# A change to a kernel

A Trainium2 kernel in raw Bass. Each change is traced through the code before it is run; then its result is given, and at the end why.

## The inputs

From the reference program:

~~~python
kernel_name = 'mk_pixart_resid_d1_seqx_r4_2f8f26'
~~~

The reference program's inputs, by name, type and shape:

~~~text
x: float32 [2, 1024, 256]
ctx_1024: float32 [2, 154, 256]
condB_tau: float32 [2]
fside_BxS2_0: float32 [2, 154]
L0_xcond_Wq: float32 [256, 256]
L0_xcond_bq: float32 [256]
L0_xcond_Wk: float32 [256, 256]
L0_xcond_bk: float32 [256]
L0_xcond_Wv: float32 [256, 256]
L0_xcond_bv: float32 [256]
L0_xcond_Wo: float32 [256, 256]
L0_xcond_bo: float32 [256]
L0_ffn_router_w: float32 [256, 8]
L0_ffn_router_b: float32 [8]
L0_ffn_w1: float32 [8, 256, 2048]
L0_ffn_b1: float32 [8, 2048]
L0_ffn_w2: float32 [8, 1024, 256]
L0_ffn_b2: float32 [8, 256]
~~~

## The kernel

This version passes the check below. Parts that the changes do not touch are left out, as marked.

~~~python
from contextlib import ExitStack
import numpy as np
import concourse.bass as bass
from concourse import mybir
ALU = mybir.AluOpType
ACT = mybir.ActivationFunctionType
AX_X = mybir.AxisListType.X
F32 = mybir.dt.float32
BF16 = mybir.dt.bfloat16
I32 = mybir.dt.int32
U32 = mybir.dt.uint32
P = 128
# ... lines 13 to 18 left out
EXPERTS, HIDDEN = 8, 1024
# ... lines 20 to 31 left out
WHOLE_TILES = 13
MIXED_TILES = 5
SLOT_TILES = WHOLE_TILES + MIXED_TILES
MIXED_AT = (3, 6, 9, 12, 15)
WHOLE_SLOTS = P * WHOLE_TILES
MIXED_PIECES = MIXED_TILES * PIECES
QUARTERS = 4
HQ = HIDDEN // QUARTERS
KH = HQ // P
HIDDEN_BLOCKS = 2 * KH
# ... lines 42 to 52 left out
EXPERT_W = KD * 2 * HQ + KH * DIM
# ... lines 54 to 72 left out
ROUND_PIECE = 1.5 * 2.0 ** 28
MAX_TILES = TOKENS // P
ARGMAX_AT = {0: (CHUNKS_LAST, 2), 1: (CHUNKS_LAST, 6)}
RANK_AT = {0: (CHUNKS_LAST, 3), 1: (CHUNKS_LAST, 7)}
PLACE_AT = {0: (CHUNKS_LAST, 4), 1: (CHUNKS_LAST, 8)}
def constants():
    p = np.arange(P)
    parts = {
        "ident": np.eye(P),
        "rest_rows": ((p[:, None] // 32 == np.arange(4)[None, :]) & (p[:, None] % 32 < REST)) * 1.0,
        "upper": (p[:, None] < p[None, :]) * 1.0,
        "minus_lane": np.tile(-p, (P, 1)),
        "first_expert": np.tile(EXPERTS - np.arange(EXPERTS), (P, 1)),
        "room_rounded": np.tile(ROUND_AT + P * p, (P, 1)),
        "token_number": P * np.arange(TILES)[None, :] + p[:, None] + 1,
        "slot_start": np.tile(P * np.arange(WHOLE_TILES), (P, 1)),
        "piece_start": np.tile(PIECE * np.arange(MIXED_PIECES), (P, 1)),
        "piece_back": np.tile((PIECE * (np.arange(MIXED_PIECES)[None, :] - np.arange(PIECES)[:, None])).reshape(1, -1), (P, 1)),
        "piece_lane": np.tile(PIECE * np.arange(PIECES), (P, 1)),
        "mixed_slot": P * np.arange(MIXED_TILES)[None, :] + p[:, None],
        "room_start": np.tile(TOKENS * np.arange(EXPERTS), (P, 1)),
        "of_expert": (p[:, None] // MAX_TILES == np.arange(EXPERTS)[None, :]) * 1.0,
        "within_room": P * (p % MAX_TILES)[:, None] * np.array([1, -1, 1, -1])[None, :],
        "one16": np.ones((P, 2 * EXPERTS)),
        "spare_row": 1 + TOKENS + np.stack([np.tile(p[:, None], (1, SLOT_TILES)),
                                            P * np.arange(SLOT_TILES)[None, :] + p[:, None]], axis=1).reshape(P, -1),
    }
    at, spans = 0, {}
    for name, a in parts.items():
        spans[name] = (at, at + a.shape[1])
        at += a.shape[1]
    return np.concatenate([np.asarray(a, np.float32) for a in parts.values()], axis=1), spans
CONSTANTS, SPANS = constants()
FIRST_CONSTANTS = SPANS["rest_rows"][1]
def build(nc, x, ctx_t, tau, delta, wq, bq, wk, bk, wv, bv, wo, bo, rw, rb, weights, b1, b2, const, ones, minus_ones, out,
          q_parts, k_parts, d_parts, rows):
    ctx = ExitStack()
    early = ExitStack()
    with ctx:
        def sb(name, shape, dt=F32, stack=ctx):
            return stack.enter_context(nc.sbuf_tensor(name, shape, dt))
        def bank(name):
            return ctx.enter_context(nc.psum_tensor(name, [P, BANK], F32))
        def sem(name):
            return ctx.enter_context(nc.semaphore(name))
        consts = sb("consts", [P, CONSTANTS.shape[1]])
        slot_row = sb("slot_row", [P, 2, SLOT_TILES], U32)
        bias_row = sb("bias_row", [P, QUARTERS, MIXED_TILES], U32)
        tile_expert = sb("tile_expert", [1, WHOLE_TILES + MIXED_PIECES], I32)
        b1_t = sb("b1_t", [P, P])
        def const_of(name):
            return consts[:, SPANS[name][0]:SPANS[name][1]]
        ident = const_of("ident")
# ... lines 126 to 131 stand in the diff
        xn_t = sb("xn_t", [P, KD, CHUNK], stack=early)
        q_split = sb("q_split", [P, 2, KD, 3, CHUNK], BF16, early)
        k_stack = sb("k_stack", [P, BATCH, HEADS, CTX_PAD], BF16, early)
        wq_by_digit = sb("wq_by_digit", [P, KD, DIM], stack=early)
        minus_ident_b = sb("minus_ident_b", [P, P], BF16, early)
        row_max = sb("row_max", [P, 2, KD, TPC, HALF], stack=early)
        max_rest = sb("max_rest", [P, KD, TPC, HALF], stack=early)
        max_split = sb("max_split", [P, KD, TPC, 3, HALF], BF16, early)
        max_t = sb("max_t", [P, KD, CHUNK], BF16, early)
        v_main = sb("v_main", [P, BATCH, HEADS, 32], stack=early)
        v_rest = sb("v_rest", [P, BATCH, GROUPS, 4, 32], stack=early)
        x_sb = sb("x_sb", [P, TILES, DIM], stack=early)
        row_buf = sb("row_buf", [P, TPC, 2 * DIM], stack=early)
        bo_sb = sb("bo_sb", [P, DIM], stack=early)
        wo_sb = sb("wo_sb", [P, KD, DIM], stack=early)
        rw_sb = sb("rw_sb", [P, KD, EXPERTS], stack=early)
        rb_sb = sb("rb_sb", [P, EXPERTS], stack=early)
        bq_sb = sb("bq_sb", [P, KD], stack=early)
        bk_sb = sb("bk_sb", [P, KD], stack=early)
        bv_sb = sb("bv_sb", [P, DIM], stack=early)
        tau_sb = sb("tau_sb", [P, BATCH], stack=early)
        stats1 = sb("stats1", [P, TILES, 6], stack=early)
        mv1 = sb("mv1", [P, TILES, 2], stack=early)
        var1 = sb("var1", [P, TILES], stack=early)
        rstd1 = sb("rstd1", [P, TILES], stack=early)
        stats2 = sb("stats2", [P, TILES, 6], stack=early)
        mv2 = sb("mv2", [P, TILES, 2], stack=early)
        var2 = sb("var2", [P, TILES], stack=early)
        rstd2 = sb("rstd2", [P, TILES], stack=early)
        sigmoid_of = sb("sigmoid_of", [P, 1], stack=early)
        minus_half = sb("minus_half", [P, TPC], stack=early)
        logits = sb("logits", [P, TILES, EXPERTS], stack=early)
        upper_b = sb("upper_b", [P, P], BF16, early)
        ones_b = sb("ones_b", [P, P], BF16, early)
        setup = early.enter_context(ExitStack())
        q_rest = sb("q_rest", [P, KD, CHUNK], stack=setup)
        wq_sb = sb("wq_sb", [P, KD, DIM], stack=setup)
        wk_sb = sb("wk_sb", [P, KD, DIM], stack=setup)
        wk_by_digit = sb("wk_by_digit", [P, KD, DIM], stack=setup)
        wv_sb = sb("wv_sb", [P, KD, DIM], stack=setup)
        v_tmp = sb("v_tmp", [P, BATCH, 2, DIM], stack=setup)
        ctx_sb = sb("ctx_sb", [P, KD, BATCH, CTX_PAD], stack=setup)
        k_full = sb("k_full", [P, BATCH, KD, CTX_PAD], stack=setup)
        k_rest = sb("k_rest", [P, BATCH, KD, CTX_PAD], stack=setup)
        k_split = sb("k_split", [P, BATCH, KD, 3, CTX_PAD], BF16, setup)
        delta_sb = sb("delta_sb", [BATCH, CTX], stack=setup)
        delta_rest = sb("delta_rest", [BATCH, CTX], stack=setup)
        delta_split = sb("delta_split", [BATCH, 3, CTX], BF16, setup)
        setup.close()
        probs = sb("probs", [P, PROBS, CHUNK], stack=early)
        attn_t = sb("attn_t", [P, 2, GROUPS, CHUNK], stack=early)
        inverse = sb("inverse", [P, TPC, HEADS], stack=early)
        attn = sb("attn", [P, TPC, DIM], stack=early)
        attn_nt = sb("attn_nt", [P, TPC, KD, P], stack=early)
        x2n_t = sb("x2n_t", [P, TPC, KD, P], stack=early)
        best = sb("best", [P, TILES], stack=early)
        key = sb("key", [P, TPC, EXPERTS], stack=early)
        onehot_b = sb("onehot_b", [P, TILES, EXPERTS], BF16, early)
        before = sb("before", [P, CHUNKS, EXPERTS], BF16, early)
        chunk_count = sb("chunk_count", [P, EXPERTS], stack=early)
        place = sb("place", [P, TPC, EXPERTS], stack=early)
        slot = sb("slot", [P, TILES], stack=early)
        room = sb("room", [P, TILES], stack=early)
        slot_lane = sb("slot_lane", [P, TILES], stack=early)
        room_hot = sb("room_hot", [P, TILES, P], stack=early)
        token_at = sb("token_at", [P, TILES, P], stack=early)
        first_tokens = sb("first_tokens", [P, P], stack=early)
        room_tokens = sb("room_tokens", [P, P], stack=early)
        rounded = sb("rounded", [P, EXPERTS], stack=early)
        full = sb("full", [P, EXPERTS], stack=early)
        nearly = sb("nearly", [P, EXPERTS], stack=early)
        wanted = sb("wanted", [P, 2 * EXPERTS], stack=early)
        wanted_sum = sb("wanted_sum", [P, 2 * EXPERTS + 1], stack=early)
        given_sum = sb("given_sum", [P, 2 * EXPERTS + 1], stack=early)
        given = sb("given", [P, 2 * EXPERTS], stack=early)
        short = sb("short", [P, EXPERTS], stack=early)
        in_pieces = sb("in_pieces", [P, EXPERTS], stack=early)
        whole_end = sb("whole_end", [P, EXPERTS], stack=early)
        pieces_end = sb("pieces_end", [P, EXPERTS], stack=early)
        pieces_first = sb("pieces_first", [P, EXPERTS], stack=early)
        plan = sb("plan", [P, 4, EXPERTS], stack=early)
        room_plan = sb("room_plan", [P, 4], stack=early)
        room_at = sb("room_at", [P, 4], stack=early)
        room_whole = sb("room_whole", [P, 2], stack=early)
        room_to_slot = sb("room_to_slot", [P, WHOLE_TILES], stack=early)
        lane_used = sb("lane_used", [P, PIECES], stack=early)
        lane_to_piece = sb("lane_to_piece", [P, PIECES, MIXED_PIECES], stack=early)
        unused = sb("unused", [P, SLOT_TILES], stack=early)
        spare = sb("spare", [P, 2, SLOT_TILES], stack=early)
        whole_ended = sb("whole_ended", [1, WHOLE_TILES, EXPERTS], stack=early)
        piece_ended = sb("piece_ended", [1, MIXED_PIECES, EXPERTS], stack=early)
        expert_f = sb("expert_f", [1, WHOLE_TILES + MIXED_PIECES], stack=early)
        mixed_ended = sb("mixed_ended", [P, MIXED_TILES, EXPERTS], stack=early)
        mixed_expert = sb("mixed_expert", [P, MIXED_TILES], stack=early)
        early.close()
        w_sb = sb("w_sb", [P, 2 * EXPERTS, EXPERT_W])
        b2_sb = sb("b2_sb", [P, EXPERTS, DIM])
        slot_in = sb("slot_in", [P, GATHERS, 2 * DIM])
        w1_now = sb("w1_now", [P, 2, KD, 2 * HQ])
        hidden = sb("hidden", [P, HIDDEN_BLOCKS, P])
        gate = sb("gate", [P, 2, KH, P])
        act_ut = sb("act_ut", [P, RING, KH, P])
        y_acc = sb("y_acc", [P, SLOT_TILES, DIM])
        slot_xt = sb("slot_xt", [P, SLOT_TILES, KD, P])
        bias_in = sb("bias_in", [P, 3, 2 * HQ])
        b2_in = sb("b2_in", [P, 2, DIM])
        mixed_u = sb("mixed_u", [P, HQ])
        mixed_ut = sb("mixed_ut", [P, KH, P])
        piece_w1 = sb("piece_w1", [P, PIECES, KD * 2 * HQ])
        piece_w2 = sb("piece_w2", [P, PIECES, KH * DIM])
        b1_rows = nc.dram_tensor("b1_rows", (QUARTERS * EXPERTS, 2 * HQ), F32).ap()
        banks = [bank(f"bank{n}") for n in range(8)]
        score_ps, st_ps, o_ps, work_ps = banks[0:2], banks[2:4], banks[4:6], banks[6:8]
        h_ps, y_ps, xin_ps = banks[0:3], banks[3:6], banks[6:8]
        s_ident = sem("s_ident")
        s_consts = sem("s_consts")
        s_k_bias = sem("s_k_bias")
        s_q_bias = sem("s_q_bias")
        s_x = [sem(f"s_x{c}") for c in range(CHUNKS)]
        s_q_weights = sem("s_q_weights")
        s_k_inputs = sem("s_k_inputs")
        s_v_inputs = sem("s_v_inputs")
        s_out_weights = sem("s_out_weights")
        s_delta = sem("s_delta")
        s_b1 = sem("s_b1")
        s_b2 = sem("s_b2")
        b1_stored = sem("b1_stored")
        b1_turned = sem("b1_turned")
        b1_copied = sem("b1_copied")
        s_quarter = [sem(f"s_quarter{q}") for q in range(QUARTERS)]
        d_stored = sem("d_stored")
        ones_first = sem("ones_first")
        ones_loaded = sem("ones_loaded")
        minus_loaded = sem("minus_loaded")
        k_loaded = [sem(f"k_loaded{b}") for b in range(BATCH)]
        first_q_loaded = [sem(f"first_q_loaded{m}") for m in range(KD)]
        q_loaded = [sem(f"q_loaded{c}") for c in range(CHUNKS)]
        rows_stored = [sem(f"rows_stored{n}") for n in range(TPC)]
        zeros_stored = sem("zeros_stored")
        gathered = [sem(f"gathered{n}") for n in range(GATHERS)]
        s_out = sem("s_out")
        warm_ready = sem("warm_ready")
        pool_ready = sem("pool_ready")
        dve_step = sem("dve_step")
        pool_step = sem("pool_step")
        k_ready = sem("k_ready")
        k_split_done = sem("k_split_done")
        d_split_done = sem("d_split_done")
        v_ready = sem("v_ready")
        v_copied = sem("v_copied")
        v_biased = sem("v_biased")
        v_done = sem("v_done")
        ident_ready = sem("ident_ready")
        ln1_stats = sem("ln1_stats")
        ln1_done = sem("ln1_done")
        xt_ready = sem("xt_ready")
        xt_copied = sem("xt_copied")
        q_ready = sem("q_ready")
        rstd1_done = sem("rstd1_done")
        rstd2_done = sem("rstd2_done")
        x_biased = sem("x_biased")
        o_copied = sem("o_copied")
        on_ready = sem("on_ready")
        o_turned = sem("o_turned")
        on_turned = sem("on_turned")
        on_copied = sem("on_copied")
        q_high = sem("q_high")
        q_rest_done = sem("q_rest_done")
        first_mid = sem("first_mid")
        first_low = sem("first_low")
        q_less = sem("q_less")
        q_mid = sem("q_mid")
        q_low = sem("q_low")
        wk_ready = sem("wk_ready")
        wq_ready = sem("wq_ready")
        k_full_done = sem("k_full_done")
        k1_step = sem("k1_step")
        minus_ready = sem("minus_ready")
        score_ready = sem("score_ready")
        max_done = sem("max_done")
        max_parts = sem("max_parts")
        mt_ready = sem("mt_ready")
        mt_copied = sem("mt_copied")
        max_loaded = [sem(f"max_loaded{m}") for m in range(KD)]
        s_bo = sem("s_bo")
        st_ready = sem("st_ready")
        probs_ready = sem("probs_ready")
        pv_done = sem("pv_done")
        proj_ready = sem("proj_ready")
        x2_done = sem("x2_done")
        ln2_stats = sem("ln2_stats")
        ln2_done = sem("ln2_done")
        x2t_ready = sem("x2t_ready")
        x2t_copied = sem("x2t_copied")
        logits_ready = sem("logits_ready")
        logits_done = sem("logits_done")
        onehot_done = sem("onehot_done")
        before_done = sem("before_done")
        rank_ready = sem("rank_ready")
        rank_read = sem("rank_read")
        hots_done = sem("hots_done")
        row_known = sem("row_known")
        last_hots = sem("last_hots")
        first_ready = sem("first_ready")
        first_copied = sem("first_copied")
        rest_ready = sem("rest_ready")
        rooms_done = sem("rooms_done")
# ... lines 339 to 344 stand in the diff
        h_ready = sem("h_ready")
        biased = sem("biased")
        gate_ready = sem("gate_ready")
        u_ready = sem("u_ready")
        w1_moved = sem("w1_moved")
        y_ready = sem("y_ready")
        y_added = sem("y_added")
        mixed_ready = sem("mixed_ready")
        w1_copied = sem("w1_copied")
        w1_copied_dve = sem("w1_copied_dve")
        w1_copied_pool = sem("w1_copied_pool")
        w2_copied = sem("w2_copied")
        ut_ready = sem("ut_ready")
        ut_copied = sem("ut_copied")
        bias_gathered = [sem(f"bias_gathered{n}") for n in range(3)]
        b2_gathered = [sem(f"b2_gathered{n}") for n in range(2)]
        block = ctx.enter_context(nc.Block())
        def stack_slot(c):
            return (c + 2) % 3
        def route_due(c, i, table):
            return [chunk for chunk, at in table.items() if (c, i) == at]
        def out_ps(t):
            n = t % TPC if t >= TILES - TPC else 0
            return (work_ps, score_ps, st_ps, o_ps)[n]
        def mixed(n):
            return n % SLOT_TILES in MIXED_AT
        def mixed_count(n):
            q, j = divmod(n, SLOT_TILES)
            return MIXED_TILES * q + sum(at <= j for at in MIXED_AT)
        def whole_count(n):
            return n + 1 - mixed_count(n)
        def tile_at(n):
            j = n % SLOT_TILES
            return WHOLE_TILES + MIXED_AT.index(j) if mixed(j) else whole_count(j) - 1
        def last_mixed(n):
            return max((i for i in range(n) if mixed(i)), default=None)
        def mixed_at(m):
            return m // MIXED_TILES * SLOT_TILES + MIXED_AT[m % MIXED_TILES]
        def whole_at(w):
            return [i for i in range(QUARTERS * SLOT_TILES) if not mixed(i)][w]
        def next_mixed(n):
            i = next((i for i in range(n + 1, QUARTERS * SLOT_TILES) if mixed(i)), None)
            back = -1 if last_mixed(n + 1) is None else last_mixed(n + 1)
            return (None, 0, 0) if mixed(n) or i is None else (i, n - back - 1, i - back - 1)
        def downs(n):
            first = [last_mixed(n)] if mixed(n) and last_mixed(n) is not None else []
            return first, [n - 2] if n >= 2 and not mixed(n - 2) else []
        steps_all = QUARTERS * SLOT_TILES
        down_order = sum((sum(downs(n), []) for n in range(steps_all)), [])
        down_order += [last_mixed(steps_all), steps_all - 2, steps_all - 1]
        def downs_before(n):
            return down_order.index(n)
        def act_pieces(n):
# ... lines 398 to 406 left out
        def w2_pieces(n, late):
# ... lines 408 to 410 left out
            last = mixed_count(back) == QUARTERS * MIXED_TILES
            places = ((0, False), (0, True), (1, False), (1, True)) if last else ((0, False), (0, True), (1, False), (2, False))
            return [(back, c) for c, place in enumerate(places) if place == (n - back, late)]
        def wait_gated(engine, n):
            if mixed(n):
                engine.wait_ge(mixed_ready, mixed_count(n))
            else:
                engine.wait_ge(u_ready, whole_count(n))
# ... lines 419 to 446 left out
        def _(sp):
# ... lines 448 to 515 left out
            sp.dma_start(b1_sb[:, :, :], b1.rearrange("p (e m) -> p e m", m=HIDDEN_BLOCKS)).then_inc(s_b1, 16)
# ... lines 517 to 543 left out
            for q in range(2, QUARTERS):
# ... lines 545 to 547 left out
        def _(pool):
# ... lines 549 to 644 left out
            def gather(j):
# ... lines 646 to 648 left out
                pool.indirect_dma_start(slot_in[:, j % GATHERS, :], None, rows,
                                        bass.IndirectOffsetOnAxis(slot_row[:, 0, tile_at(j):tile_at(j) + 1], 0)).then_inc(gathered[j % GATHERS], 16)
            def gather_bias(q, m):
# ... lines 652 to 654 left out
                pool.indirect_dma_start(bias_in[:, at % 3, :], None, b1_rows,
                                        bass.IndirectOffsetOnAxis(bias_row[:, q, m:m + 1], 0)).then_inc(bias_gathered[at % 3], 16)
            def gather_b2(m):
                if m >= 2:
                    pool.wait_ge(y_started, MIXED_AT[m - 2] + 1)
                pool.indirect_dma_start(b2_in[:, m % 2, :], None, b2.rearrange("(e n) -> e n", n=DIM),
                                        bass.IndirectOffsetOnAxis(bias_row[:, 0, m:m + 1], 0)).then_inc(b2_gathered[m % 2], 16)
            experts = [None] * MIXED_PIECES
            def copy_w1(n, c):
                at = PIECES * (tile_at(n) - WHOLE_TILES) + c
                q = n // SLOT_TILES
                if q == 1:
                    experts[at] = pool.value_load(tile_expert[0:1, WHOLE_TILES + at:WHOLE_TILES + at + 1], min_val=0, max_val=EXPERTS - 1)
                pool.wait_ge(s_quarter[q], 16 * EXPERTS)
                pool.wait_ge(h_ready, last_mixed(n) + 1)
                pool.tensor_copy(piece_w1[:, c, :], w_sb[:, bass.ds(q % 2 * EXPERTS + experts[at], 1),
                                                         0:KD * 2 * HQ].rearrange("p o n -> p (o n)")).then_inc(w1_copied_pool, 1)
            def start_y(j):
                pool.wait_ge(gathered[j % GATHERS], 16 * (j // GATHERS + 1))
                now = slot_in[:, j % GATHERS, :]
                at = tile_at(j)
                if mixed(j):
                    m = at - WHOLE_TILES
                    pool.wait_ge(b2_gathered[m % 2], 16 * (m // 2 + 1))
                    added = b2_in[:, m % 2, :]
                else:
                    expert = pool.value_load(tile_expert[0:1, at:at + 1], min_val=0, max_val=EXPERTS - 1)
                    added = b2_sb[:, bass.ds(expert, 1), :].rearrange("p o n -> p (o n)")
                pool.tensor_tensor(y_acc[:, at, :], now[:, DIM:2 * DIM], added, ALU.add).then_inc(y_started, 1)
            def store_out(j):
                pool.wait_ge(y_added, downs_before(SLOT_TILES * (QUARTERS - 1) + j) + 1)
                pool.indirect_dma_start(out, bass.IndirectOffsetOnAxis(slot_row[:, 1, tile_at(j):tile_at(j) + 1], 0), y_acc[:, tile_at(j), :],
# ... lines 687 to 700 left out
            last_quarter = SLOT_TILES * (QUARTERS - 1)
            left = [n - last_quarter for n in down_order if n >= last_quarter]
            for n in range(SLOT_TILES - 2, QUARTERS * SLOT_TILES):
                for i, c in pool_pieces(n):
                    copy_w1(i, c)
                if mixed(n + 2) and n + 2 >= SLOT_TILES and n + 2 < QUARTERS * SLOT_TILES:
# ... lines 707 to 715 left out
        def _(pe):
# ... lines 717 to 993 left out
            pe.wait_ge(s_b1, 16)
            pe.transpose(score_ps[1][:, 0:P], b1_sb[:, :, :].rearrange("p e m -> p (e m)"), ident).then_inc(b1_turned, 1)
# ... lines 996 to 999 left out
            pe.matmul(st_ps[0][:, 0:WHOLE_TILES], room_tokens[:, :], room_to_slot[:, :], start=True, stop=True)
            for c in range(PIECES):
                for lane in range(PIECES):
                    ins = pe.matmul(st_ps[0][PIECE * c:PIECE * (c + 1), WHOLE_TILES:SLOT_TILES],
# ... lines 1004 to 1007 left out
            experts = [None] * WHOLE_TILES
            def load_expert(n):
                experts[n] = pe.value_load(tile_expert[0:1, n:n + 1], min_val=0, max_val=EXPERTS - 1)
            def expert_weights(n, first, last):
                which = n // SLOT_TILES % 2 * EXPERTS + experts[tile_at(n)]
                return w_sb[:, bass.ds(which, 1), first:last].rearrange("p o n -> p (o n)")
# ... lines 1014 to 1022 left out
            def up(n):
# ... lines 1024 to 1026 left out
                elif n >= RING:
                    pe.wait_ge(u_ready, whole_count(n - RING))
                if j == 0:
                    pe.wait_ge(s_quarter[q], 16 * EXPERTS)
                if mixed(n):
# ... lines 1032 to 1037 left out
                    for c in range(PIECES):
                        for k in range(KD):
                            ins = pe.matmul(h_ps[j % RING][PIECE * c:PIECE * (c + 1), :],
                                            slot_xt[:, tile_at(n), k, PIECE * c:PIECE * (c + 1)],
                                            piece_w1[:, c, 2 * HQ * k:2 * HQ * (k + 1)], start=(k == 0), stop=(k == KD - 1))
                else:
                    pe.wait_ge(w1_moved, whole_count(n))
                    for m in range(HIDDEN_BLOCKS):
                        for k in range(KD):
                            ins = pe.matmul(h_ps[j % RING][:, P * m:P * (m + 1)], w1_now[:, whole_count(n) % 2, k, P * m:P * (m + 1)],
                                            slot_xt[:, tile_at(n), k, :], start=(k == 0), stop=(k == KD - 1))
                ins.then_inc(h_ready, 1)
            def turn_u(n):
                pe.wait_ge(mixed_ready, mixed_count(n))
                pe.wait_ge(xin_copied, min(n + 3, SLOT_TILES))
                for k in range(KH):
# ... lines 1054 to 1056 left out
            def down(n):
# ... lines 1058 to 1061 left out
                if mixed(n):
                    pe.wait_ge(ut_copied, mixed_count(n))
                    pe.wait_ge(w2_copied, PIECES * mixed_count(n))
                    for c in range(PIECES):
                        for k in range(KH):
                            ins = pe.matmul(y_ps[d % RING][PIECE * c:PIECE * (c + 1), 0:DIM],
                                            mixed_ut[:, k, PIECE * c:PIECE * (c + 1)],
                                            piece_w2[:, c, DIM * k:DIM * (k + 1)], start=(k == 0), stop=(k == KH - 1))
                else:
                    pe.wait_ge(u_ready, whole_count(n))
                    for k in range(KH):
                        ins = pe.matmul(y_ps[d % RING][:, 0:DIM], act_ut[:, whole_count(n) % RING, k, :],
                                        expert_weights(n, at + DIM * k, at + DIM * (k + 1)), start=(k == 0), stop=(k == KH - 1))
# ... lines 1075 to 1077 left out
            load_expert(0)
            load_expert(1)
            turn_in(0)
            for n in range(QUARTERS * SLOT_TILES):
# ... lines 1082 to 1091 left out
                if n + 2 < WHOLE_TILES:
                    load_expert(n + 2)
# ... lines 1094 to 1100 left out
        def _(act):
# ... lines 1102 to 1107 left out
            def q_part(c, m, part):
                return act.activation(q_split[:, c % 2, m, part, :], q_ps(c)[m][:, :], ACT.Identity, bias=bq_sb[:, m:m + 1])
# ... lines 1110 to 1193 left out
                               (PROJECT_1, lambda chunk: q_highs(chunk, 1)),
                               (LESS_HIGH_0, lambda chunk: q_mids(chunk, 0)), (LESS_HIGH_1, lambda chunk: q_mids(chunk, 1)),
                               (LESS_MID_0, lambda chunk: q_lows(chunk, 0)), (LESS_MID_1, lambda chunk: q_lows(chunk, 1))):
                    for chunk in q_due(c, i, at):
                        do(chunk)
                for chunk, unit in unit_due(c, i, 0):
                    exps(chunk, unit)
                for chunk, unit in unit_due(c, i, 1):
                    if unit % UNITS_PER_GROUP == UNITS_PER_GROUP - 1:
                        copy_o(chunk, unit // UNITS_PER_GROUP)
            act.activation(sigmoid_of[:, :], minus_half[:, 0:1], ACT.Sigmoid)
            for t in range(TILES - TPC, TILES):
                copy_on(t)
            act.wait_ge(first_ready, 1)
            act.activation(first_tokens[:, :], out_ps(TILES - 1)[1][:, 0:P], ACT.Copy).then_inc(first_copied, 1)
            for t in range(TILES - TPC, TILES):
                copy_x2(t)
            act.wait_ge(b1_turned, 1)
            act.activation(b1_t[:, :], score_ps[1][:, 0:P], ACT.Copy).then_inc(b1_copied, 1)
            def copy_in(j):
                act.wait_ge(xin_ready, j + 1)
                act.activation(slot_xt[:, tile_at(j), :, :].rearrange("p k n -> p (k n)"), xin_ps[j % 2][:, 0:DIM],
                               ACT.Copy).then_inc(xin_copied, 1)
            experts = [None] * (WHOLE_TILES + MIXED_PIECES)
            def load_expert(n):
                experts[n] = act.value_load(tile_expert[0:1, n:n + 1], min_val=0, max_val=EXPERTS - 1)
            def move_w1(n):
                q = n // SLOT_TILES
                act.wait_ge(s_quarter[q], 16 * EXPERTS)
                if q == 0:
                    load_expert(tile_at(n))
                if whole_count(n) > 2:
                    act.wait_ge(h_ready, whole_at(whole_count(n) - 3) + 1)
                act.activation(w1_now[:, whole_count(n) % 2, :, :].rearrange("p k n -> p (k n)"),
                               w_sb[:, bass.ds(q % 2 * EXPERTS + experts[tile_at(n)], 1), 0:KD * 2 * HQ].rearrange("p o n -> p (o n)"),
                               ACT.Copy).then_inc(w1_moved, 1)
            def copy_w1(n, c):
                q = n // SLOT_TILES
                at = WHOLE_TILES + PIECES * (tile_at(n) - WHOLE_TILES) + c
                act.wait_ge(s_quarter[q], 16 * EXPERTS)
                if q == 0:
                    load_expert(at)
                if last_mixed(n) is not None:
                    act.wait_ge(h_ready, last_mixed(n) + 1)
                act.activation(piece_w1[:, c, :], w_sb[:, bass.ds(q % 2 * EXPERTS + experts[at], 1), 0:KD * 2 * HQ].rearrange("p o n -> p (o n)"),
                               ACT.Copy).then_inc(w1_copied, 1)
            def gates(n):
                j = n % SLOT_TILES
                if n >= 2:
                    wait_gated(act, n - 2)
                if mixed(n):
                    act.wait_ge(biased, mixed_count(n))
                    act.activation(gate[:, n % 2, :, :], hidden[:, KH:2 * KH, :], ACT.Sigmoid).then_inc(gate_ready, 1)
# ... lines 1247 to 1256 stand in the diff
                if last_mixed(n) is not None:
                    act.wait_ge(y_ready, downs_before(last_mixed(n)) + 1)
                act.activation(mixed_ut[:, :, :].rearrange("p k n -> p (k n)"), xin_ps[n % 2][:, 0:DIM],
# ... lines 1260 to 1266 stand in the diff
            copy_w1(mixed_at(0), 0)
            copy_in(0)
            copy_w1(mixed_at(0), 1)
            copy_in(1)
            for n in range(QUARTERS * SLOT_TILES):
                if 1 <= n and n + 1 < QUARTERS * SLOT_TILES and not mixed(n + 1):
                    move_w1(n + 1)
                if n + 2 < SLOT_TILES:
                    copy_in(n + 2)
                for i, c in act_pieces(n):
                    copy_w1(i, c)
                if n >= 1 and mixed(n - 1):
                    copy_ut(n - 1)
                gates(n)
        @block.vector
        def _(dve):
            count = [0]
            def step(ins):
                ins.then_inc(dve_step, 1)
                count[0] += 1
            def settle():
                dve.wait_ge(dve_step, count[0])
            def split3(full, rest, high, mid, low, signal):
                settle()
                step(dve.tensor_copy(high, full))
                settle()
                step(dve.tensor_tensor(rest, full, high, ALU.subtract))
                settle()
                step(dve.tensor_copy(mid, rest))
                settle()
                dve.tensor_tensor(low, rest, mid, ALU.subtract).then_inc(signal, 1)
            def stats1_of(c):
                dve.wait_ge(s_x[c], 16)
                for t in range(TPC * c, TPC * (c + 1)):
                    step(dve.bn_stats(stats1[:, t, :], x_sb[:, t, :]))
                settle()
                for t in range(TPC * c, TPC * (c + 1)):
                    ins = dve.bn_aggr(mv1[:, t, :], stats1[:, t, :])
                ins.then_inc(ln1_stats, 1)
            def norm1(c):
                dve.wait_ge(rstd1_done, c + 1)
                if c >= 2:
                    dve.wait_ge(xt_ready, KD * (c - 1))
                for t in range(TPC):
                    n = TPC * c + t
                    ins = dve.tensor_scalar(xn[:, c % 2, t, :], x_sb[:, n, :], mv1[:, n, 0:1], rstd1[:, n:n + 1],
                                            ALU.subtract, ALU.mult)
                ins.then_inc(ln1_done, 1)
            def rest_of_first_q(m):
                dve.wait_ge(q_high, m + 1)
                dve.scalar_tensor_tensor(q_rest[:, m, :], work_ps[m][:, :], bq_sb[:, m:m + 1], q_split[:, 0, m, 0, :],
                                         ALU.add, ALU.subtract).then_inc(q_rest_done, 1)
                dve.wait_ge(q_rest_done, m + 1)
# ... lines 1320 to 1542 left out
            def ends(ap, partitions, n):
                return ap[0:partitions, :].rearrange("p (o e) -> p o e", o=1).to_broadcast([partitions, n, EXPERTS])
            def starts(ap, partitions, n):
                return ap[0:partitions, :].rearrange("p (j o) -> p j o", o=1).to_broadcast([partitions, n, EXPERTS])
            step(dve.tensor_tensor(whole_ended[:, :, :], starts(const_of("slot_start"), 1, WHOLE_TILES),
                                   ends(whole_end, 1, WHOLE_TILES), ALU.is_ge))
            step(dve.tensor_tensor(piece_ended[:, :, :], starts(const_of("piece_start"), 1, MIXED_PIECES),
                                   ends(pieces_end, 1, MIXED_PIECES), ALU.is_ge))
            settle()
            step(dve.tensor_reduce(expert_f[:, 0:WHOLE_TILES], whole_ended[:, :, :], AX_X, ALU.add))
            step(dve.tensor_reduce(expert_f[:, WHOLE_TILES:], piece_ended[:, :, :], AX_X, ALU.add))
            settle()
            dve.tensor_scalar(tile_expert[:, :], expert_f[:, :], float(EXPERTS - 1), None, ALU.min).then_inc(tables_done, 1)
            dve.wait_ge(rest_ready, 1)
            dve.wait_ge(first_copied, 1)
            dve.tensor_tensor(room_tokens[:, :], work_ps[1][:, 0:P], first_tokens[:, :], ALU.add).then_inc(rooms_done, 1)
            def both(ap):
                return ap.rearrange("p (o j) -> p o j", o=1).to_broadcast([P, 2, SLOT_TILES])
            token_of = st_ps[0][:, 0:SLOT_TILES]
            dve.wait_ge(info_ready, 1)
            step(dve.tensor_scalar(unused[:, :], token_of, 0.0, None, ALU.is_equal))
            settle()
            step(dve.tensor_tensor(spare[:, :, :], both(unused[:, :]),
                                   const_of("spare_row").rearrange("p (w j) -> p w j", w=2), ALU.mult))
            settle()
            dve.scalar_tensor_tensor(slot_row[:, :, :], both(token_of), -1.0, spare[:, :, :], ALU.add,
                                     ALU.add).then_inc(routed, 1)
            step(dve.tensor_tensor(mixed_ended[:, :, :], starts(const_of("mixed_slot"), P, MIXED_TILES),
                                   ends(pieces_end, P, MIXED_TILES), ALU.is_ge))
            settle()
            step(dve.tensor_reduce(mixed_expert[:, :], mixed_ended[:, :, :], AX_X, ALU.add))
            settle()
            for q in range(QUARTERS):
                ins = dve.tensor_scalar(bias_row[:, q, :], mixed_expert[:, :], float(EXPERTS - 1), float(EXPERTS * q), ALU.min, ALU.add)
            ins.then_inc(tables_done, 1)
            experts = [None] * (WHOLE_TILES + MIXED_PIECES)
            def load_expert(n):
                experts[n] = dve.value_load(tile_expert[0:1, n:n + 1], min_val=0, max_val=EXPERTS - 1)
            def bias(n):
                j = n % SLOT_TILES
                dve.wait_ge(h_ready, n + 1)
                if mixed_count(n) > 1:
                    dve.wait_ge(mixed_ready, mixed_count(n) - 1)
                dve.wait_ge(bias_gathered[(mixed_count(n) - 1) % 3], 16 * ((mixed_count(n) - 1) // 3 + 1))
                dve.tensor_tensor(hidden[:, :, :].rearrange("p m n -> p (m n)"), h_ps[j % RING][:, :],
                                  bias_in[:, (mixed_count(n) - 1) % 3, :], ALU.add).then_inc(biased, 1)
            def gated(n):
                q, j = divmod(n, SLOT_TILES)
                dve.wait_ge(gate_ready, n + 1)
                if mixed(n):
                    if mixed_count(n) > 1:
                        dve.wait_ge(ut_ready, mixed_count(n) - 1)
                    dve.tensor_tensor(mixed_u[:, :], hidden[:, 0:KH, :].rearrange("p m n -> p (m n)"),
                                      gate[:, n % 2, :, :].rearrange("p m n -> p (m n)"), ALU.mult).then_inc(mixed_ready, 1)
# ... lines 1597 to 1606 stand in the diff
                j = n % SLOT_TILES
                d = downs_before(n)
                dve.wait_ge(y_ready, d + 1)
                if n < SLOT_TILES:
                    dve.wait_ge(y_started, j + 1)
                dve.tensor_tensor(y_acc[:, tile_at(n), :], y_ps[d % RING][:, 0:DIM], y_acc[:, tile_at(n), :], ALU.add).then_inc(y_added, 1)
            def copy_w1(n, c):
                at = WHOLE_TILES + PIECES * (tile_at(n) - WHOLE_TILES) + c
                load_expert(at)
                if last_mixed(n) is not None:
                    dve.wait_ge(h_ready, last_mixed(n) + 1)
                dve.wait_ge(s_quarter[0], 16 * EXPERTS)
                dve.tensor_copy(piece_w1[:, c, :], w_sb[:, bass.ds(experts[at], 1), 0:KD * 2 * HQ].rearrange("p o n -> p (o n)")
                                ).then_inc(w1_copied_dve, 1)
            def copy_w2(n, c):
                q = n // SLOT_TILES
                dve.wait_ge(s_quarter[q], 16 * EXPERTS)
                if last_mixed(n) is not None:
                    dve.wait_ge(y_ready, downs_before(last_mixed(n)) + 1)
                at = WHOLE_TILES + PIECES * (tile_at(n) - WHOLE_TILES) + c
                if q == 0 and experts[at] is None:
                    load_expert(at)
                dve.tensor_copy(piece_w2[:, c, :], w_sb[:, bass.ds(q % 2 * EXPERTS + experts[at], 1),
# ... lines 1630 to 1636 stand in the diff
                copy_w2(mixed_at(0), c)
            for n in range(QUARTERS * SLOT_TILES):
                mixed_down, whole_down = downs(n)
                for i in mixed_down:
# ... lines 1641 to 1648 stand in the diff
                for i in whole_down:
                    add_y(i)
                for i, c in dve_pieces(n):
                    copy_w1(i, c)
                for i, c in w2_pieces(n, True):
                    copy_w2(i, c)
                if n == SLOT_TILES + 2:
                    dve.wait_ge(y_started, SLOT_TILES)
            for i in down_order[-3:]:
                add_y(i)
def kernel(**inputs):
    import concourse.bacc as _bacc
    from concourse.bass_utils import run_bass_kernel_spmd as _run
    a = {name: np.ascontiguousarray(value) for name, value in inputs.items()}
    ctx_t = np.zeros((BATCH, DIM, CTX_PAD), np.float32)
    ctx_t[:, :, :CTX] = a["ctx_1024"].transpose(0, 2, 1)
    w1 = a["L0_ffn_w1"].reshape(EXPERTS, KD, P, 2, QUARTERS, HQ).transpose(4, 2, 0, 1, 3, 5)
    w2 = a["L0_ffn_w2"].reshape(EXPERTS, QUARTERS, KH, P, DIM).transpose(1, 3, 0, 2, 4)
    arrays = {
        "x": a["x"].reshape(TOKENS, DIM),
        "ctx_t": ctx_t.reshape(BATCH, KD, P, CTX_PAD).transpose(2, 1, 0, 3).reshape(P, KD * BATCH, CTX_PAD),
        "tau": a["condB_tau"],
        "delta": a["fside_BxS2_0"],
        "wq": a["L0_xcond_Wq"].T, "bq": a["L0_xcond_bq"].reshape(KD, P).T,
        "wk": a["L0_xcond_Wk"].T, "bk": a["L0_xcond_bk"].reshape(KD, P).T,
        "wv": a["L0_xcond_Wv"].T, "bv": a["L0_xcond_bv"],
        "wo": a["L0_xcond_Wo"].T, "bo": a["L0_xcond_bo"],
        "rw": a["L0_ffn_router_w"], "rb": a["L0_ffn_router_b"],
        "weights": np.concatenate([w1.reshape(QUARTERS, P, EXPERTS, -1), w2.reshape(QUARTERS, P, EXPERTS, -1)], axis=3),
        "b1": a["L0_ffn_b1"].reshape(EXPERTS, 2, QUARTERS, KH, P).transpose(4, 2, 0, 1, 3).reshape(P, -1),
        "b2": a["L0_ffn_b2"].reshape(-1),
        "const": CONSTANTS,
        "ones": np.ones((STACK - SPLIT, HEADS * CHUNK), mybir.dt.np(BF16)),
        "minus_ones": np.tile(np.where(np.arange(CTX_PAD) < CTX, -1.0, 0.0).astype(mybir.dt.np(BF16)),
                              (STACK_T - STACK, BATCH * HEADS)),
    }
    nc = _bacc.Bacc("TRN2", target_bir_lowering=False, num_devices=1)
    feeds, args = {}, []
    for name, value in arrays.items():
        value = np.ascontiguousarray(value)
        feeds[f"in_{name}_dram"] = value
        args.append(nc.dram_tensor(f"in_{name}_dram", value.shape, mybir.dt.from_np(value.dtype), kind="ExternalInput").ap())
    args.append(nc.dram_tensor("out_dram", (TOKENS + P * SLOT_TILES, DIM), F32, kind="ExternalOutput").ap())
    args.append(nc.dram_tensor("q_parts", (CHUNKS, DIM, 3, CHUNK), BF16).ap())
    args.append(nc.dram_tensor("k_parts", (BATCH, DIM, 3, CTX_PAD), BF16).ap())
    args.append(nc.dram_tensor("d_parts", (BATCH, 3, CTX), BF16).ap())
    args.append(nc.dram_tensor("rows", (TOKENS + P, 2 * DIM), F32).ap())
    build(nc, *args)
    r = _run(nc, [feeds], core_ids=[0])
    return r.results[0]["out_dram"][:TOKENS].reshape(BATCH, SEQ, DIM)
~~~

## The check

Each version is built for the chip and then run in the instruction-level simulator with its race detector on. The run must end, and the outputs must be finite and agree with the reference within bounds. A version can fail by a data race, a semaphore race, a deadlock, NaN or inf, wrong values, a read of memory that it has not written, or a refusal by the build. The simulator fills memory that was never written with NaN and refuses most reads of bytes that still belong to an earlier tile.

## Change 1, to the kernel above

~~~diff
--- before.py
+++ after.py
@@ -126,6 +126,7 @@
         warm = sb("warm", [P, CHUNK], BF16)
         ident_b = sb("ident_b", [P, P], BF16)[:, :]
         b1_sb = sb("b1_sb", [P, QUARTERS * EXPERTS, HIDDEN_BLOCKS])
+        b1_of = sb("b1_of", [P, WHOLE_TILES, QUARTERS, HIDDEN_BLOCKS])
         sb("first_experts", [P, EARLY_EXPERTS * EXPERT_W], stack=early)
         q_stack = sb("q_stack", [P, 3, HEADS, CHUNK], BF16, early)
         xn = sb("xn", [P, 2, TPC, DIM], stack=early)
@@ -339,6 +340,7 @@
         info_ready = sem("info_ready")
         routed = sem("routed")
         tables_done = sem("tables_done")
+        b1_placed = sem("b1_placed")
         xin_ready = sem("xin_ready")
         xin_copied = sem("xin_copied")
         y_started = sem("y_started")
@@ -1247,10 +1249,11 @@
                 else:
                     act.wait_ge(h_ready, n + 1)
                     q = n // SLOT_TILES
+                    if q == 0:
+                        act.wait_ge(b1_placed, whole_count(n))
                     for m in range(KH):
-                        b1_now = b1_sb[:, bass.ds(q * EXPERTS + experts[tile_at(n)], 1), KH + m:KH + m + 1]
                         ins = act.activation(gate[:, n % 2, m, :], h_ps[j % RING][:, P * (KH + m):P * (KH + m + 1)], ACT.Sigmoid,
-                                             bias=b1_now.rearrange("p o n -> p (o n)"))
+                                             bias=b1_of[:, tile_at(n), q, KH + m:KH + m + 1])
                     ins.then_inc(gate_ready, 1)
             def copy_ut(n):
                 act.wait_ge(ut_ready, mixed_count(n))
@@ -1260,7 +1263,6 @@
                                ACT.Copy).then_inc(ut_copied, 1)
             act.wait_ge(tables_done, 1)
             act.wait_ge(rooms_done, 2)
-            act.wait_ge(s_b1, 16)
             move_w1(0)
             move_w1(1)
             act.wait_ge(routed, 1)
@@ -1597,10 +1599,11 @@
                 else:
                     if whole_count(n) > RING:
                         dve.wait_ge(y_ready, downs_before(whole_at(whole_count(n) - 1 - RING)) + 1)
+                    if q == 0:
+                        dve.wait_ge(b1_placed, whole_count(n))
                     for m in range(KH):
-                        b1_now = b1_sb[:, bass.ds(q * EXPERTS + experts[tile_at(n)], 1), m:m + 1]
                         ins = dve.scalar_tensor_tensor(act_ut[:, whole_count(n) % RING, m, :], h_ps[j % RING][:, P * m:P * (m + 1)],
-                                                       b1_now.rearrange("p o n -> p (o n)"), gate[:, n % 2, m, :],
+                                                       b1_of[:, tile_at(n), q, m:m + 1], gate[:, n % 2, m, :],
                                                        ALU.add, ALU.mult)
                     ins.then_inc(u_ready, 1)
             def add_y(n):
@@ -1630,7 +1633,10 @@
                                                         KD * 2 * HQ:].rearrange("p o n -> p (o n)")).then_inc(w2_copied, 1)
             dve.wait_ge(s_b1, 16)
             dve.wait_ge(tables_done, 2)
-            load_expert(0)
+            for w in range(WHOLE_TILES):
+                load_expert(w)
+                dve.tensor_copy(b1_of[:, w, :, :], b1_sb[:, :, :].rearrange("p (q e) m -> p q e m", q=QUARTERS)[:, :, bass.ds(experts[w], 1), :]
+                                .rearrange("p q o m -> p q (o m)")).then_inc(b1_placed, 1)
             copy_w1(mixed_at(0), 2)
             copy_w1(mixed_at(0), 3)
             for c in range(PIECES):
@@ -1641,8 +1647,6 @@
                     add_y(i)
                 if mixed(n):
                     bias(n)
-                if n + 1 < WHOLE_TILES:
-                    load_expert(n + 1)
                 for i, c in w2_pieces(n, False):
                     copy_w2(i, c)
                 gated(n)
~~~

### Trace

1. The hunks, in order.
- `b1_of` is a new SBUF buffer `[P, 13, 4, 4]` F32, placed after `b1_sb` and before the `early` stack.
- `b1_placed` is a new semaphore.
- `gates`: the bias operand moves from `b1_sb` with a run-time index to static `b1_of`, with a wait on `b1_placed` in quarter 0.
- The ACT prologue loses `act.wait_ge(s_b1, 16)`.
- `gated`: its scalar operand moves to `b1_of`, with the same kind of wait.
- The DVE prologue has 13 `load_expert` calls and 13 copies `b1_sb` -> `b1_of`, each incrementing `b1_placed`, in place of `load_expert(0)`.
- The DVE loop loses `load_expert(n + 1)`.

2. Shapes. `HQ` = 256, `KH` = 2 and `HIDDEN_BLOCKS` = 4. `b1_sb` is `[128, 32, 4]`. The source view `"p (q e) m -> p q e m", q=QUARTERS` gives `[128, 4, 8, 4]` with element steps 32, 4, 1. Slicing e by `bass.ds(experts[w], 1)` gives `[128, 4, 1, 4]`, and `"p q o m -> p q (o m)"` gives `[128, 4, 4]`, steps 32 and 1. The merged o has size 1, so the merge loses nothing. The destination `b1_of[:, w, :, :]` is `[128, 4, 4]`. Shapes agree, and the partition dimension stays dim 0, as the Trainium skill's SBUF page requires.

3. Are the values the same as before? The old index was `q * EXPERTS + experts[tile]`, column `KH + m` or `m`. In the new view, element (q, e, m) lies at 32q + 4e + m, which is row 8q + e, column m. For q = 2, e = 5 that is 84 = 4 * 21, and 2 * 8 + 5 = 21. The new reads take `b1_of[:, tile_at(n), q, ...]` with the same column. With `max_val=EXPERTS - 1` the largest row is 3 * 8 + 7 = 31, inside 32.

4. Are the new operands legal? `bias=b1_of[:, tile_at(n), q, KH + m:KH + m + 1]` is `[P, 1]` F32 in SBUF. The DVE scalar `b1_of[:, tile_at(n), q, m:m + 1]` is also `[P, 1]`. Both start at partition 0, as do `gate` and `act_ut`, so no quadrant mismatch appears. The new copy has one SBUF input and an SBUF output. Legal.

5. Is `b1_sb` loaded before the copies? `dve.wait_ge(s_b1, 16)` precedes them, and `sp.dma_start(b1_sb[:, :, :], ...).then_inc(s_b1, 16)` is the full count, which the skill's DMA page names as the point where all data has landed. The PE transpose also only reads `b1_sb`. No printed line writes it afterwards.

6. Is `tile_expert` ready for the 13 register loads? `tile_expert` is written with `.then_inc(tables_done, 1)`, and `ins.then_inc(tables_done, 1)` follows from the last `bias_row` write on the same queue. `dve.wait_ge(tables_done, 2)` needs both, and comes before the loop. Entries 0 to 12 are whole tiles, all filled from `expert_f[:, 0:WHOLE_TILES]`.

7. Does every read of `b1_of` follow its write? First trip, n = 0: `whole_count(0)` = 1, `tile_at` = 0. ACT waits for `b1_placed` >= 1, the completion of copy w = 0. DVE waits likewise, which also covers the same-engine read-after-write that the skill's VectorE page says DRAIN does not make safe. Middle trip, n = 7: mixed positions up to 7 are 3 and 6, so `whole_count` = 8 - 2 = 6 and the tile is 5; the wait for 6 covers copies 0 to 5, since all increments come from one in-order queue. Last trip of the quarter, n = 17: `whole_count` = 13, tile 12, wait 13, and all copies are covered.

8. Quarters 1 to 3 have no wait. At n = 18, `tile_at` = 0 and q = 1. Each copy writes all four q rows of its tile, and both ACT and DVE passed `b1_placed` >= 13 at n = 17 in their own streams. Every later read is ordered behind that wait. Nothing writes `b1_of` again, so there is no overwrite hazard either.

9. Could the increments satisfy a wait wrongly? Only the 13 DVE copies increment `b1_placed`; it is never cleared, and the maximum wait value is 13. The per-copy increments match w + 1 exactly. Semaphore race closed.

10. Does removing ACT's `s_b1` wait leave a bare read? Printed ACT uses of `b1_sb` were only in `gates`, now gone. `b1_t` is filled from `score_ps[1]` after `b1_turned`, whose transpose follows `pe.wait_ge(s_b1, 16)`. The wait goes with its reader.

11. Does removing `load_expert(n + 1)` leave a `None` index? DVE uses of `experts` are: the new loop with w just loaded; `copy_w1`, which calls `load_expert(at)` itself with at >= 13; and `copy_w2`, which loads when `q == 0 and experts[at] is None`. In later quarters mixed entries were loaded in quarter 0. `gated` no longer indexes `experts`. Closed. ACT keeps its own list, filled in `move_w1` and `copy_w1` for the weights. Values for whole tiles on DVE no longer need to survive all quarters, so live registers fall rather than rise.

12. Deadlock? ACT at `gates(0)` now needs the first DVE copy. Before it, DVE waits for `s_b1` (SP's load) and `tables_done` (its own earlier work), as before. Nothing in the copy loop waits for ACT, PE or Pool. The following `copy_w1` and `copy_w2` keep their former waits. The copies are finite and come before DVE's main loop, so its `b1_placed` waits can always be met.

13. Space. `b1_of` adds 13 * 4 * 4 * 4 = 832 bytes per partition. Later-phase buffers with `DIM` = 256 and `KD` = 2: `w_sb` 98304, `b2_sb` 8192, `w1_now` 8192, `hidden` 2048, `gate` 2048, `act_ut` 3072 (RING 3), `y_acc` 18432, `slot_xt` 18432, `bias_in` 6144, `b2_in` 2048, `mixed_u` and `mixed_ut` 2048, `piece_w1` 16384, `piece_w2` 8192: 193536. Persistent ones come to about 5596 if `CHUNK` is 512: `consts` 2936, `slot_row` 144, `bias_row` 80, `tile_expert` 132, `b1_t` 512, `warm` 1024, `ident_b` 256, `b1_sb` 512. With `slot_in` at 2048 per slot and an assumed `GATHERS` of 4, the total is 193536 + 8192 + 5596 + 832 = 208156, against about 212992 (208 KiB). `GATHERS` is in omitted lines; a value up to 6 would still fit. The early phase depends on `EARLY_EXPERTS` and other omitted constants, so its total cannot be formed; 832 bytes is small growth.

14. Does shifting addresses break the overlay of `first_experts` and `w_sb`? `b1_of` is allocated on `ctx` before both. `first_experts` is the first `early` buffer and `w_sb` the first after `early.close()`, so they still start at the same place. The early experts' region stays untouched by other early buffers.

15. Weighing. Values, ordering, indices and operands all close. The riskiest new access is the unguarded read of `b1_of` in quarters 1 to 3, closed by `act.wait_ge(b1_placed, whole_count(n))` and its DVE twin reaching 13 at n = 17. The remaining doubt is the early-phase space and the builder's handling of a run-time slice in a rearranged 4-D view. The forecast is a pass.

Verdict before the run: it passes the check (chance of passing: 89 in 100).

### Result

The version passed the check. It also gave the right result on a Trainium2 chip.

## Why change 1 passed

A near version failed with a data race:

~~~text
RaceCondition: Single-core race (core 0)
WRITE(b1_of) without proper synchronization with prior op READ(row_buf) that updates rows_stored1 to 64, but this WRITE only waited on rows_stored1 >= 48. The prior op is SDMA packets on HWDGE queue of SP (qSPDynamicHW) engines 0,1,2,3,4,5,6,7,8,9,10,11,12,13,14,15 (#77 on engine 0).
Prior Instruction I-169 :  SP DMACopy wait:S[ln2_done]>=14 out=[dt.float32@rows_set+851968:[[512, 128], [1, 512]]] in=[dt.float32@row_buf_set+512:[[2048, 128], [1, 512]]] queue=qSPDynamicHW mode=Copy oob_is_err=True cce_op=AluOpType.bypass single_packet=False ant_dge_precooked=True  update:S[rows_stored1]+=16
[cut]
~~~

From that version to this one:

~~~diff
--- before.py
+++ after.py
@@ -127,4 +127,5 @@
         ident_b = sb("ident_b", [P, P], BF16)[:, :]
         b1_sb = sb("b1_sb", [P, QUARTERS * EXPERTS, HIDDEN_BLOCKS])
+        b1_of = sb("b1_of", [P, WHOLE_TILES, QUARTERS, HIDDEN_BLOCKS])
         sb("first_experts", [P, EARLY_EXPERTS * EXPERT_W], stack=early)
         q_stack = sb("q_stack", [P, 3, HEADS, CHUNK], BF16, early)
@@ -232,5 +233,4 @@
         gate = sb("gate", [P, 2, KH, P])
         act_ut = sb("act_ut", [P, RING, KH, P])
-        b1_of = sb("b1_of", [P, WHOLE_TILES, QUARTERS, HIDDEN_BLOCKS])
         y_acc = sb("y_acc", [P, SLOT_TILES, DIM])
         slot_xt = sb("slot_xt", [P, SLOT_TILES, KD, P])
~~~

The easiest place to break was where `b1_of` lives. Its line now stands before `sb("first_experts", ..., stack=early)` and uses the default `ctx` stack, so its bytes lie under no `early` buffer.

The near version allocated it after `gate` and `act_ut`, that is after `early.close()`, where buffers reuse the early bytes. The message names the pair: WRITE(`b1_of`) against READ(`row_buf`). I-169 is an SP DMA reading from `row_buf_set+512`, which is `row_buf[:, 1, :]`, and it brings `rows_stored1` to 64, while the write was ordered only behind 48, one store short.

The DVE copies run after waits on `s_b1` and `tables_done`; neither counts the last row stores. From the skill's DMA page, only the full increment shows that a DMA has finished, so an engine's write to a buffer laid over its source must be ordered behind that completion. With bytes of its own, `b1_of` needs no such wait.

The other risks close too. Each of 13 copies adds one to `b1_placed`, all four quarters of a tile are written by one copy, and both readers reach `whole_count(17)` = 13 before quarter 1.

The trace in hindsight. The forecast was right. Steps 7 to 9 carried the forecast: every read of `b1_of` follows its copy. They hold for the near version too, so what parts the two runs is the placement of `b1_of`. 

Step 14 saw that `b1_of` stands on `ctx` before both stacks, but asked only whether "`first_experts`" and "`w_sb`" still overlay. It did not ask whether the early copies could write over live early bytes, which is the fault of the near version, and step 15 named another access as the riskiest.

Step 13 rested on left-out constants (`DIM`, `KD`, `PIECES`, `TILES`, `CHUNK`, `GATHERS`, `RING`); the message's row width of 512 agrees with `DIM` = 256. The pass settles its open doubts, early-phase space and the rearranged run-time slice, for this build.

To carry over. When a change adds a buffer that is written early, check whether its allocation stands before or after the closing of the early stack, and if after, which pending DMA still reads the reused bytes and up to what semaphore value the writer has waited.
